# GNN layer in raw Bass: pre-layer-norm node path, windowed one-hot segment sum over sorted edges, split-precision MLP, and a guarded wide fallback

A Trainium2 kernel in raw Bass, reviewed for correctness before it was run.

## The reference

~~~python
import numpy as np
import jax
import jax.numpy as jnp
def _softmax(x, axis=-1):
    return jax.nn.softmax(x, axis=axis)
def _gelu(x):
    return jax.nn.gelu(x, approximate=True)
def _silu(x):
    return jax.nn.silu(x)
def _sigmoid(x):
    return jax.nn.sigmoid(x)
def _layernorm(x, axis=-1, eps=1e-05):
    m = jnp.mean(x, axis=axis, keepdims=True)
    v = jnp.var(x, axis=axis, keepdims=True)
    return (x - m) / jnp.sqrt(v + eps)
def _scatter_add(tgt, idx, src, axis=0):
    return tgt.at[idx].add(src)
def _segment_sum(src, seg, n):
    return jax.ops.segment_sum(src, seg, n)
kernel_name = 'mk_gnn_preln_d1_gnn_r8_a14c38'
def setup_inputs(seed: int=0):
    np.random.seed(seed)
    _w = jnp.asarray
    def _rec_inputs():
        import jax
        import jax.numpy as jnp
        _gk = jax.random.key(seed)
        x = -0.000202 + 1 * jax.random.normal(jax.random.fold_in(_gk, 1), (6250, 128), jnp.float32)
        _s = jax.random.randint(jax.random.fold_in(_gk, 2), (50000,), 0, 6250, jnp.int32)
        _d = jax.random.randint(jax.random.fold_in(_gk, 3), (50000,), 0, 6250, jnp.int32)
        _loop = jnp.arange(6250, dtype=jnp.int32)
        src = jnp.concatenate([_s, _d, _loop])
        dst = jnp.concatenate([_d, _s, _loop])
        _o = jnp.argsort(dst, stable=True)
        src = src[_o]
        dst = dst[_o]
        edge_attr_128 = -8.16379e-05 + 0.999858 * jax.random.normal(jax.random.fold_in(_gk, 12), (106250, 128), jnp.float32)
        return (x, src, dst, edge_attr_128)
    x, src, dst, edge_attr_128 = _rec_inputs()
    def _L0_gnn_setup():
        import jax, jax.numpy as jnp
        import numpy as np
        N_NODES = 6250
        N_EDGES = 100000
        F_X = 128
        F_E = 128
        HIDDEN = 512
        F_OUT = 128
        key = jax.random.key(seed)
        k1, k2, k3, k4, k5, k6 = jax.random.split(key, 6)
        nodes = jax.random.normal(k1, (N_NODES, F_X), dtype=jnp.float32)
        edge_attr = jax.random.normal(k2, (N_EDGES, F_E), dtype=jnp.float32)
        senders = jax.random.randint(k3, (N_EDGES,), 0, N_NODES, dtype=jnp.int32)
        receivers = jax.random.randint(k4, (N_EDGES,), 0, N_NODES, dtype=jnp.int32)
        W1 = jax.random.normal(k5, (F_E + F_X, HIDDEN), dtype=jnp.float32) * (1.0 / np.sqrt(F_E + F_X))
        b1 = jnp.zeros((HIDDEN,), dtype=jnp.float32)
        W2 = jax.random.normal(k6, (HIDDEN, F_OUT), dtype=jnp.float32) * (1.0 / np.sqrt(HIDDEN))
        b2 = jnp.zeros((F_OUT,), dtype=jnp.float32)
        return {'nodes': nodes, 'edge_attr': edge_attr, 'senders': senders, 'receivers': receivers, 'W1': W1, 'b1': b1, 'W2': W2, 'b2': b2}
    _L0_gnn_all = _L0_gnn_setup()
    _L0_gnn_in = {k: v for k, v in _L0_gnn_all.items() if k in ('W1', 'b1', 'W2', 'b2')}
    del _L0_gnn_all
    return {'x': x, 'src': src, 'dst': dst, 'edge_attr_128': edge_attr_128, 'L0_gnn_W1': _L0_gnn_in['W1'], 'L0_gnn_b1': _L0_gnn_in['b1'], 'L0_gnn_W2': _L0_gnn_in['W2'], 'L0_gnn_b2': _L0_gnn_in['b2']}
def reference(x, src, dst, edge_attr_128, L0_gnn_W1, L0_gnn_b1, L0_gnn_W2, L0_gnn_b2):
    import jax
    import jax.numpy as jnp
    def _L0_gnn_ref(nodes, edge_attr, senders, receivers, W1, b1, W2, b2):
        import jax, jax.numpy as jnp
        import numpy as np
        N_NODES = 6250
        N_EDGES = 100000
        F_X = 128
        F_E = 128
        HIDDEN = 512
        F_OUT = 128
        agg = jax.ops.segment_sum(edge_attr, receivers, num_segments=N_NODES)
        x = jnp.concatenate([agg, nodes], axis=1)
        h = jax.nn.relu(x @ W1 + b1)
        return h @ W2 + b2
    h = jnp.maximum(_layernorm(x, axis=-1), 0.0)
    x = x + _L0_gnn_ref(h, edge_attr_128, src, dst, L0_gnn_W1, L0_gnn_b1, L0_gnn_W2, L0_gnn_b2)
    return x
_drawn_inputs = setup_inputs
def setup_inputs(seed=0):
    import zlib
    import numpy as np
    out = dict(_drawn_inputs(seed))
    spreads = {'L0_gnn_b1': (0.0, 0.1), 'L0_gnn_b2': (0.0, 0.1)}
    factors = {}
    for name, (base, spread) in spreads.items():
        noise = np.random.default_rng([zlib.crc32(name.encode()), seed]).standard_normal(out[name].shape)
        drawn = base * np.exp(spread * noise) if base else spread * noise
        out[name] = jnp.asarray(drawn.astype(out[name].dtype))
    for name, factor in factors.items():
        out[name] = (out[name] * factor).astype(out[name].dtype)
    return out
~~~

## The kernel

A first version; none has passed the check yet.

The kernel adds a two-layer MLP over [segment sum of edge features, relu(layernorm(x))] to x, in 25 blocks of 256 nodes. Because dst is sorted, each 384-edge chunk touches a short run of nodes, so a 32-wide one-hot matmul sums it and the result is transposed and added into aggT at a base read from a register. The hidden layer runs in fp32r with hi/lo splits, and five engines are pipelined by hand-written semaphores. A flag computed from the data selects a dense 512-wide pass if a chunk leaves its window or strays too far from its expected place.

~~~python
from contextlib import ExitStack
import concourse.bass as bass
from concourse import mybir
P = 128
F32 = mybir.dt.float32
F32R = mybir.dt.float32r
I32 = mybir.dt.int32
ALU = mybir.AluOpType
ACT = mybir.ActivationFunctionType
AX_X = mybir.AxisListType.X
G = 3
CHUNK = P * G
W = 32
TILES = 4
ROUND = TILES * CHUNK
RING = 8
HOTS = 8
BLOCK = 2 * P
SLACK = 3 * CHUNK
WIDE = 512
CLEARS = 8
def graph_layer(nc, x, dst, edge_attr, W1, b1, W2, b2, out):
    N, F = x.shape
    E = edge_attr.shape[0]
    H = W1.shape[1]
    HT = H // P
    MEAN = E // N
    FULL = E // CHUNK
    REST = E - FULL * CHUNK
    GR = 7
    KREST = REST // GR
    NR = FULL // TILES
    NROUNDS = NR + 1
    NB = -(-N // BLOCK)
    NLAST = N - (NB - 1) * BLOCK
    NWIDE = -(-(N + W) // WIDE)
    CC = FULL - 2 * P
    assert F == P and H == HT * P and HT == 4 and E == MEAN * N
    assert FULL % TILES == 0 and REST == KREST * GR and 0 < KREST <= P and 0 < CC <= P
    assert NLAST % 2 == 0 and NB % 2 == 1
    def rounds_by(b):
        if b >= NB - 1:
            return NROUNDS
        need = MEAN * BLOCK * (b + 1) + SLACK
        return min(-(-need // ROUND), NR)
    for b in range(NB - 1):
        assert ROUND * rounds_by(b) - SLACK >= MEAN * BLOCK * (b + 1) or rounds_by(b) == NROUNDS
    ROUNDS = [list(range(rounds_by(b - 1) if b else 0, rounds_by(b))) for b in range(NB)]
    assert max(len(r) for r in ROUNDS) <= 4
    def chunks_of(r):
        return [FULL] if r == NR else list(range(r * TILES, (r + 1) * TILES))
    def chunks_by(b):
        return min(rounds_by(b) * TILES, FULL) + (rounds_by(b) == NROUNDS)
    def width(b):
        return NLAST // 2 if isinstance(b, int) and b == NB - 1 else P
    with ExitStack() as ctx:
        def sb(name, shape, dt=F32):
            return ctx.enter_context(nc.sbuf_tensor(name, shape, dt))
        def sem(name):
            return ctx.enter_context(nc.semaphore(name))
        edges = sb("edges", [P, RING, TILES * G * F])
        aggT = sb("aggT", [P, NWIDE * WIDE])
        hT_hi = sb("hT_hi", [P, N], F32R)
        hT_lo = sb("hT_lo", [P, N], F32R)
        xs = sb("xs", [P, NB, 2 * F])
        onehot = sb("onehot", [P, HOTS, TILES * G, W])
        relA = sb("relA", [P, CHUNK])
        relB = sb("relB", [P, CHUNK])
        relC = sb("relC", [CC, CHUNK])
        relD = sb("relD", [1, REST])
        relT = sb("relT", [P, FULL, G])
        relT_rest = sb("relT_rest", [P, GR])
        colA = sb("colA", [P, 8])
        colB = sb("colB", [P, 8])
        colC = sb("colC", [CC, 8])
        colD = sb("colD", [1, 8])
        limit = sb("limit", [P, 3])
        base_tab = sb("base_tab", [1, NROUNDS * TILES], I32)
        over = sb("over", [1, 2])
        flag = sb("flag", [1, 1], I32)
        iota = sb("iota", [P, WIDE])
        ident = sb("ident", [P, P])
        sums = sb("sums", [P, 2, 4 * F])
        w1 = sb("w1", [P, 2, H])
        w1_hi = sb("w1_hi", [P, 2, H], F32R)
        w1_lo = sb("w1_lo", [P, 2, H], F32R)
        agg_hi = sb("agg_hi", [P, 2, BLOCK], F32R)
        agg_lo = sb("agg_lo", [P, 2, BLOCK], F32R)
        w2 = sb("w2", [P, HT, F])
        b1_row = sb("b1_row", [HT, P])
        b1_col = sb("b1_col", [P, HT])
        b2_all = sb("b2_all", [P, F])
        negmean = sb("negmean", [P, 2, 2])
        squares = sb("squares", [P, 2, 2])
        var = sb("var", [P, 2, 2])
        rstd = sb("rstd", [P, 2, 2])
        shift = sb("shift", [P, 2, 2])
        power = sb("power", [P, 2])
        xn = sb("xn", [P, 2, 2, F])
        hidden = [sb(f"hidden{i}", [P, HT, BLOCK]) for i in range(2)]
        outrow = sb("outrow", [P, 2, 2 * F])
        early = [h[:, :, :].rearrange("p t n -> p (t n)").bitcast(I32) for h in hidden]
        dstA = early[0][:, 0:CHUNK]
        dstB = early[0][:, CHUNK:2 * CHUNK]
        dstC = early[1][0:CC, 0:CHUNK]
        dstD = early[1][0:1, CHUNK:CHUNK + REST]
        iota_i = outrow[:, :, :].rearrange("p a n -> p (a n)").bitcast(I32)
        limit_i = early[0][:, 2 * CHUNK:2 * CHUNK + 3]
        wide_dst = w1[:, 0, 0:GR]
        wide_base = w1[:, 0, GR:GR + NWIDE]
        wide_hot = edges[:, 1:4, :].rearrange("p a b -> p (a b)")
        scratch = edges[:, 4, 0:CHUNK]
        bank = [ctx.enter_context(nc.psum_tensor(f"bank{i}", [P, 512], F32)) for i in range(8)]
        sums_ps = bank[0]
        turn_ps = bank[1]
        tr_ps = bank[2]
        hid_ps = bank[3:5]
        out_ps = bank[5]
        row_ps = bank[6]
        misc_ps = bank[7]
        dst_landed = [sem(f"dst_landed{i}") for i in range(4)]
        x_first_landed = sem("x_first_landed")
        x_landed = [sem(f"x_landed{i}") for i in range(4)]
        x_last_landed = sem("x_last_landed")
        b1_landed = sem("b1_landed")
        b2_landed = sem("b2_landed")
        w1_landed = sem("w1_landed")
        w2_landed = sem("w2_landed")
        edges_landed = [sem(f"edges_landed{i}") for i in range(RING)]
        const_step = sem("const_step")
        ident_ready = sem("ident_ready")
        limit_ready = sem("limit_ready")
        iota_i_ready = sem("iota_i_ready")
        iota_ready = sem("iota_ready")
        agg_cleared = sem("agg_cleared")
        rel_ready = sem("rel_ready")
        rel_turned = sem("rel_turned")
        rel_copied = sem("rel_copied")
        bases_turned = sem("bases_turned")
        bases_ready = sem("bases_ready")
        overrun_ready = sem("overrun_ready")
        overrun_turned = sem("overrun_turned")
        flag_ready = sem("flag_ready")
        onehot_ready = sem("onehot_ready")
        round_summed = sem("round_summed")
        sums_copied = sem("sums_copied")
        sums_turned = sem("sums_turned")
        agg_added = sem("agg_added")
        means_ready = sem("means_ready")
        squares_ready = sem("squares_ready")
        var_ready = sem("var_ready")
        pow_ready = sem("pow_ready")
        rstd_ready = sem("rstd_ready")
        xn_ready = sem("xn_ready")
        residual_ready = sem("residual_ready")
        b1_ready = sem("b1_ready")
        w1_hi_ready = sem("w1_hi_ready")
        w1_ready = sem("w1_ready")
        agg_hi_ready = sem("agg_hi_ready")
        agg_lo_ready = sem("agg_lo_ready")
        h_turned = sem("h_turned")
        hT_hi_ready = sem("hT_hi_ready")
        hT_lo_ready = sem("hT_lo_ready")
        hidden_summed = sem("hidden_summed")
        hidden_ready = sem("hidden_ready")
        out_summed = sem("out_summed")
        out_added = sem("out_added")
        stored = [sem(f"stored{i}") for i in range(2)]
        vec_step = sem("vec_step")
        wide_rel_ready = sem("wide_rel_ready")
        wide_turned = sem("wide_turned")
        wide_copied = sem("wide_copied")
        wide_landed = sem("wide_landed")
        wide_dst_ready = sem("wide_dst_ready")
        wide_hot_ready = sem("wide_hot_ready")
        wide_summed = sem("wide_summed")
        wide_added = sem("wide_added")
        rounds_v = edge_attr[0:FULL * CHUNK, :].rearrange("(r t p g) f -> p r t (g f)", p=P, g=G, t=TILES)
        chunks_v = edge_attr[0:FULL * CHUNK, :].rearrange("(c p g) f -> p c (g f)", p=P, g=G)
        rest_v = edge_attr[FULL * CHUNK:E, :].rearrange("(p g) f -> p (g f)", g=GR)
        x_v = x[0:(NB - 1) * BLOCK, :].rearrange("(b p j) f -> p b (j f)", p=P, j=2)
        x_last_v = x[(NB - 1) * BLOCK:N, :].rearrange("(p j) f -> p (j f)", j=2)
        out_v = out[0:(NB - 1) * BLOCK, :].rearrange("(b p j) f -> p b (j f)", p=P, j=2)
        out_last_v = out[(NB - 1) * BLOCK:N, :].rearrange("(p j) f -> p (j f)", j=2)
        block = ctx.enter_context(nc.Block())
        @block.sync
        def _(sp):
            def load(r):
                if r >= RING:
                    sp.wait_ge(round_summed, r - RING + 1)
                slot = r % RING
                if r == NR:
                    sp.dma_start(edges[0:KREST, slot, 0:GR * F], rest_v).then_inc(edges_landed[slot], 16)
                else:
                    sp.dma_start(edges[:, slot, :].rearrange("p (t n) -> p t n", t=TILES),
                                 rounds_v[:, r, :, :]).then_inc(edges_landed[slot], 16)
            def load_x(b):
                if b - 3 >= 4:
                    sp.wait_ge(x_landed[b % 4], 16 * ((b - 3) // 4))
                sp.dma_start(xs[:, b, :], x_v[:, b, :]).then_inc(x_landed[b % 4], 16)
            def store(n, par, b):
                sp.wait_ge(out_added, n + 1)
                w = width(b)
                if w == P:
                    sp.dma_start(out_v[:, bass.ds(b, 1), :], outrow[:, par:par + 1, :]).then_inc(stored[par], 16)
                else:
                    sp.dma_start(out_last_v, outrow[0:w, par, :]).then_inc(stored[par], 16)
            sp.dma_start(dstA[:, :], dst[0:P * CHUNK].rearrange("(c e) -> c e", e=CHUNK)).then_inc(dst_landed[0], 16)
            load(0)
            sp.dma_start(dstB[:, :], dst[P * CHUNK:2 * P * CHUNK].rearrange("(c e) -> c e", e=CHUNK)
                         ).then_inc(dst_landed[1], 16)
            sp.dma_start(dstC[:, :], dst[2 * P * CHUNK:FULL * CHUNK].rearrange("(c e) -> c e", e=CHUNK)
                         ).then_inc(dst_landed[2], 16)
            sp.dma_start(dstD[:, :], dst[FULL * CHUNK:E].rearrange("(a e) -> a e", a=1)).then_inc(dst_landed[3], 16)
            for r in range(1, RING):
                load(r)
            for k in range(NB):
                if 3 <= k + 3 < NB - 1:
                    load_x(k + 3)
                if k >= 3:
                    store(k - 3, (k - 3) % 2, k - 3)
                for r in ROUNDS[k]:
                    if r + RING < NROUNDS:
                        load(r + RING)
            for b in range(NB - 3, NB):
                store(b, b % 2, b)
            sp.wait_ge(stored[0], 16 * (NB // 2 + 1))
            sp.wait_ge(stored[1], 16 * (NB // 2))
            sp.wait_ge(flag_ready, 1)
            again = sp.value_load(flag[0:1, 0:1], min_val=0, max_val=1)
            with sp.If(again > 0):
                with sp.Fori(0, FULL) as c:
                    sp.wait_ge(wide_summed, c * NWIDE + 1)
                    sp.dma_start(edges[:, 0:1, 0:G * F], chunks_v[:, bass.ds(c, 1), :]).then_inc(wide_landed, 16)
                sp.wait_ge(wide_summed, FULL * NWIDE + 1)
                sp.dma_start(edges[0:KREST, 0, 0:GR * F], rest_v).then_inc(wide_landed, 16)
                with sp.Fori(0, NB - 1) as b:
                    store(NB + b, 0, b)
                store(2 * NB - 1, 0, NB - 1)
                sp.wait_ge(stored[0], 16 * (NB // 2 + 1 + NB))
        @block.gpsimd
        def _(pool):
            def spread(b):
                w, par = width(b), b % 2
                pool.wait_ge(squares_ready, b + 1)
                nc.gpsimd.tensor_scalar(var[0:w, par, :], squares[0:w, par, :], 1.0 / F, 1e-5, ALU.mult,
                                        ALU.add).then_inc(var_ready, 1)
                pool.wait_ge(var_ready, b + 1)
                nc.gpsimd.tensor_tensor(rstd[0:w, par, :], var[0:w, par, :], power[0:w, :], ALU.pow).then_inc(pow_ready, 1)
                pool.wait_ge(pow_ready, b + 1)
                nc.gpsimd.tensor_tensor(shift[0:w, par, :], negmean[0:w, par, :], rstd[0:w, par, :],
                                        ALU.mult).then_inc(rstd_ready, 1)
            nc.gpsimd.memset(ident[:, :], 0.0).then_inc(const_step, 1)
            nc.gpsimd.iota(iota_i[:, 0:WIDE], [[1, WIDE]], base=0, channel_multiplier=0).then_inc(iota_i_ready, 1)
            for i in range(3):
                nc.gpsimd.iota(limit_i[:, i:i + 1], [[0, 1]], base=i * P * CHUNK - SLACK,
                               channel_multiplier=CHUNK).then_inc(const_step, 1)
            nc.gpsimd.memset(power[:, :], -0.5).then_inc(const_step, 1)
            pool.wait_ge(const_step, 5)
            nc.gpsimd.affine_select(out=ident[:, :], in_=ident[:, :], compare_op=ALU.not_equal, fill=1.0,
                                    base=0, pattern=[[-1, P]], channel_multiplier=1).then_inc(ident_ready, 1)
            nc.gpsimd.tensor_copy(limit[:, :], limit_i[:, :]).then_inc(limit_ready, 1)
            n = NWIDE * WIDE // CLEARS
            for i in range(CLEARS):
                nc.gpsimd.memset(aggT[:, i * n:(i + 1) * n], 0.0).then_inc(agg_cleared, 1)
                if i < 2:
                    spread(i)
            for b in range(2, NB):
                spread(b)
        @block.scalar
        def _(act):
            act.dma_start(xs[:, 0:3, :], x_v[:, 0:3, :]).then_inc(x_first_landed, 16)
            act.dma_start(w1[:, :, :], W1.rearrange("(t p) h -> p t h", p=P)).then_inc(w1_landed, 16)
            act.dma_start(b1_row[:, :], b1.rearrange("(t p) -> t p", p=P)).then_inc(b1_landed, 16)
            act.dma_start(b2_all[:, :], b2.partition_broadcast(P)).then_inc(b2_landed, 16)
            act.dma_start(w2[:, :, :], W2.rearrange("(t p) f -> p t f", p=P)).then_inc(w2_landed, 16)
            act.dma_start(xs[0:NLAST // 2, NB - 1, :], x_last_v).then_inc(x_last_landed, 16)
            def means(b):
                w, par = width(b), b % 2
                if b < 3:
                    act.wait_ge(x_first_landed, 16)
                elif b == NB - 1:
                    act.wait_ge(x_last_landed, 16)
                else:
                    act.wait_ge(x_landed[b % 4], 16 * ((b - 3) // 4 + 1))
                if b >= 2:
                    act.wait_ge(h_turned, b - 1)
                for j in range(2):
                    ins = nc.scalar.activation(xn[0:w, par, j, :], xs[0:w, b, j * F:(j + 1) * F], ACT.Copy,
                                               scale=-1.0 / F, accum_out=negmean[0:w, par, j:j + 1])
                ins.then_inc(means_ready, 1)
            def sum_squares(b):
                w, par = width(b), b % 2
                act.wait_ge(means_ready, b + 1)
                for j in range(2):
                    ins = nc.scalar.activation(xn[0:w, par, j, :], xs[0:w, b, j * F:(j + 1) * F], ACT.Square,
                                               bias=negmean[0:w, par, j:j + 1], accum_out=squares[0:w, par, j:j + 1])
                ins.then_inc(squares_ready, 1)
            def normalise(b):
                w, par = width(b), b % 2
                act.wait_ge(rstd_ready, b + 1)
                for j in range(2):
                    ins = nc.scalar.activation(xn[0:w, par, j, :], xs[0:w, b, j * F:(j + 1) * F], ACT.Relu,
                                               bias=shift[0:w, par, j:j + 1], scale=rstd[0:w, par, j:j + 1])
                ins.then_inc(xn_ready, 1)
            def h_out(b):
                w = width(b)
                act.wait_ge(h_turned, b + 1)
                nc.scalar.activation(hT_hi[:, b * BLOCK:b * BLOCK + 2 * w], tr_ps[:, 0:2 * w],
                                     ACT.Copy).then_inc(hT_hi_ready, 1)
            def copy_sums(k):
                act.wait_ge(round_summed, rounds_by(k))
                if k >= 2:
                    act.wait_ge(sums_turned, k - 1)
                rows, n = (W, F) if k == NB - 1 else (P, len(ROUNDS[k]) * F)
                nc.scalar.activation(sums[0:rows, k % 2, 0:n], sums_ps[0:rows, 0:n], ACT.Copy).then_inc(sums_copied, 1)
            def round_agg(n, par, b, added):
                w = width(b)
                act.wait_ge(agg_added, added)
                if isinstance(n, int) and n >= 2:
                    act.wait_ge(hidden_summed, 2 * n - 2)
                nc.scalar.activation(agg_hi[:, par, 0:2 * w].rearrange("f (j p) -> f j p", j=2),
                                     aggT[:, bass.ds(b * BLOCK, 2 * w)].rearrange("f (p j) -> f j p", j=2),
                                     ACT.Copy).then_inc(agg_hi_ready, 1)
            def relu(n, par, b):
                w = width(b)
                for t in range(HT):
                    if t % 2 == 0:
                        act.wait_ge(hidden_summed, 2 * n + t // 2 + 1)
                    if t == 0 and not (isinstance(n, int) and n < 2):
                        act.wait_ge(out_summed, n - 1)
                    nc.scalar.activation(hidden[par][:, t, 0:2 * w],
                                         hid_ps[t // 2][:, (t % 2) * 2 * w:(t % 2 + 1) * 2 * w], ACT.Relu,
                                         bias=b1_col[:, t:t + 1]).then_inc(hidden_ready, 1)
            act.wait_ge(iota_i_ready, 1)
            nc.scalar.activation(iota[:, :], iota_i[:, 0:WIDE], ACT.Copy).then_inc(iota_ready, 1)
            means(0)
            sum_squares(0)
            normalise(0)
            means(1)
            sum_squares(1)
            normalise(1)
            act.wait_ge(w1_landed, 16)
            nc.scalar.activation(w1_hi[:, :, :], w1[:, :, :], ACT.Copy).then_inc(w1_hi_ready, 1)
            for k in range(NB):
                h_out(k)
                if k + 2 < NB:
                    means(k + 2)
                if k >= 1:
                    round_agg(k - 1, (k - 1) % 2, k - 1, chunks_by(k - 1))
                if k + 2 < NB:
                    sum_squares(k + 2)
                copy_sums(k)
                if k + 2 < NB:
                    normalise(k + 2)
                if k == 0:
                    act.wait_ge(rel_turned, 3)
                    nc.scalar.activation(b1_col[:, :], misc_ps[:, 96:96 + HT], ACT.Copy).then_inc(b1_ready, 1)
                    act.wait_ge(b1_ready, 1)
                if k >= 1:
                    relu(k - 1, (k - 1) % 2, k - 1)
            round_agg(NB - 1, (NB - 1) % 2, NB - 1, FULL + 1)
            relu(NB - 1, (NB - 1) % 2, NB - 1)
            act.wait_ge(flag_ready, 1)
            again = act.value_load(flag[0:1, 0:1], min_val=0, max_val=1)
            with act.If(again > 0):
                act.wait_ge(wide_added, FULL * NWIDE + NWIDE)
                def again_block(b):
                    act.wait_ge(stored[0], 16 * (NB // 2 + 1 + b))
                    round_agg(NB + b, 0, b, FULL + 1)
                    relu(NB + b, 0, b)
                with act.Fori(0, NB - 1) as b:
                    again_block(b)
                again_block(NB - 1)
        @block.vector
        def _(dve):
            links = [0]
            def link(ins):
                links[0] += 1
                ins.then_inc(vec_step, 1)
                dve.wait_ge(vec_step, links[0])
            def build(r):
                if r >= HOTS:
                    dve.wait_ge(round_summed, r - HOTS + 1)
                slot = r % HOTS
                if r == NR:
                    hot, of, p = onehot[0:KREST, slot, 0:GR, :], relT_rest[0:KREST, :], KREST
                else:
                    hot, p = onehot[:, slot, :, :], P
                    of = relT[:, r * TILES:(r + 1) * TILES, :].rearrange("p c g -> p (c g)")
                n = of.shape[-1]
                nc.vector.tensor_tensor(hot, of.unsqueeze(2).to_broadcast([p, n, W]),
                                        iota[0:p, 0:W].unsqueeze(1).to_broadcast([p, n, W]),
                                        ALU.is_equal).then_inc(onehot_ready, 1)
            def add_b2(b):
                w = width(b)
                dve.wait_ge(xn_ready, b + 1)
                if b == 0:
                    dve.wait_ge(b2_landed, 16)
                r = xs[0:w, b, :].rearrange("p (j f) -> p j f", j=2)
                nc.vector.tensor_tensor(r, r, b2_all[0:w, :].unsqueeze(1).to_broadcast([w, 2, F]),
                                        ALU.add).then_inc(residual_ready, 1)
            def rest_of_h(b):
                w = width(b)
                dve.wait_ge(hT_hi_ready, b + 1)
                cols = slice(b * BLOCK, b * BLOCK + 2 * w)
                nc.vector.tensor_tensor(hT_lo[:, cols], tr_ps[:, 0:2 * w], hT_hi[:, cols].bitcast(F32),
                                        ALU.subtract).then_inc(hT_lo_ready, 1)
            def rest_of_agg(n, par, b):
                w = width(b)
                dve.wait_ge(agg_hi_ready, n + 1)
                split = lambda t: t.rearrange("f (j p) -> f j p", j=2)
                nc.vector.tensor_tensor(split(agg_lo[:, par, 0:2 * w]),
                                        aggT[:, bass.ds(b * BLOCK, 2 * w)].rearrange("f (p j) -> f j p", j=2),
                                        split(agg_hi[:, par, 0:2 * w].bitcast(F32)), ALU.subtract).then_inc(agg_lo_ready, 1)
            def finish(n, par, b):
                w = width(b)
                dve.wait_ge(out_summed, n + 1)
                if isinstance(n, int):
                    dve.wait_ge(residual_ready, n + 1)
                    if n >= 2:
                        dve.wait_ge(stored[par], 16 * (n // 2))
                nc.vector.tensor_tensor(outrow[0:w, par, :], out_ps[0:w, 0:2 * F],
                                        xs[0:w, bass.ds(b, 1), :].rearrange("p b f -> p (b f)"),
                                        ALU.add).then_inc(out_added, 1)
            def add_sums(k):
                dve.wait_ge(sums_turned, k + 1)
                for i, r in enumerate(ROUNDS[k]):
                    cs = chunks_of(r)
                    _, bases = nc.values_load_multi_w_load_instructions(
                        base_tab[0:1, r * TILES:r * TILES + len(cs)], engines=[dve.engine], min_val=0,
                        max_val=N - 1, skip_runtime_bounds_check_because="clamped when written")
                    for j, c in enumerate(cs):
                        if c:
                            dve.wait_ge(agg_added, c)
                        win = aggT[:, bass.ds(bases[j], W)]
                        at = i * F + j * W
                        nc.vector.tensor_tensor(win, turn_ps[:, at:at + W], win, ALU.add).then_inc(agg_added, 1)
            def relative(i, d, col, rel):
                dve.wait_ge(dst_landed[i], 16)
                link(nc.vector.tensor_copy(col[:, 0:1], d[:, 0:1]))
                nc.vector.tensor_scalar(rel[:, :], d[:, :], col[:, 0:1], None, ALU.subtract).then_inc(rel_ready, 1)
            def turned_ab(i, done, first=0, last=P):
                nc.vector.tensor_copy(
                    relT[:, i * P + first:i * P + last, :].rearrange("p c g -> p g c"),
                    hid_ps[i][:, 0:G * P].rearrange("p (g c) -> p g c", c=P)[:, :, first:last]).then_inc(done, 1)
            def turned_cd(done):
                nc.vector.tensor_copy(relT[:, 2 * P:FULL, :].rearrange("p c g -> p g c"),
                                      misc_ps[:, 0:G * CC].rearrange("p (g c) -> p g c", c=CC)).then_inc(done, 1)
                nc.vector.tensor_copy(relT_rest[0:KREST, :], misc_ps[0:KREST, 64:64 + GR]).then_inc(done, 1)
            def overrun(col, rel, lim):
                link(nc.vector.tensor_reduce(col[:, 1:2], rel[:, :], AX_X, ALU.max))
                link(nc.vector.tensor_reduce(col[:, 2:3], rel[:, :], AX_X, ALU.min))
                if lim is None:
                    link(nc.vector.tensor_scalar(col[:, 3:4], col[:, 0:1], float(-MEAN), float(FULL * CHUNK - SLACK),
                                                 ALU.mult, ALU.add))
                else:
                    link(nc.vector.scalar_tensor_tensor(col[:, 3:4], col[:, 0:1], float(-MEAN), lim, ALU.mult, ALU.add))
                link(nc.vector.scalar_tensor_tensor(col[:, 4:5], col[:, 2:3], -1.0, col[:, 3:4], ALU.mult, ALU.max))
                nc.vector.scalar_tensor_tensor(col[:, 5:6], col[:, 1:2], float(-(W - 1)), col[:, 4:5], ALU.add,
                                               ALU.max).then_inc(overrun_ready, 1)
            relative(0, dstA, colA, relA)
            dve.wait_ge(rel_turned, 1)
            turned_ab(0, rel_copied, 0, 4 * TILES)
            dve.wait_ge(rel_copied, 1)
            dve.wait_ge(iota_ready, 1)
            for r in ROUNDS[0]:
                build(r)
            turned_ab(0, rel_copied, 4 * TILES, P)
            relative(1, dstB, colB, relB)
            relative(2, dstC, colC, relC)
            relative(3, dstD, colD, relD)
            dve.wait_ge(w1_hi_ready, 1)
            nc.vector.tensor_tensor(w1_lo[:, :, :], w1[:, :, :], w1_hi[:, :, :].bitcast(F32),
                                    ALU.subtract).then_inc(w1_ready, 1)
            for k in range(NB):
                if k >= 1:
                    if k == 1:
                        dve.wait_ge(agg_cleared, CLEARS)
                    add_sums(k - 1)
                rest_of_h(k)
                if k >= 1:
                    rest_of_agg(k - 1, (k - 1) % 2, k - 1)
                if k >= 3:
                    finish(k - 3, (k - 3) % 2, k - 3)
                if k == 0:
                    dve.wait_ge(rel_turned, 2)
                    turned_ab(1, rel_copied)
                    dve.wait_ge(rel_turned, 3)
                    turned_cd(rel_copied)
                    dve.wait_ge(bases_turned, 1)
                    nc.vector.tensor_scalar(base_tab[:, 0:FULL], row_ps[0:1, 0:FULL], 0.0, float(N - 1), ALU.max,
                                            ALU.min).then_inc(bases_ready, 1)
                    nc.vector.tensor_scalar(base_tab[:, FULL:FULL + 1], colD[:, 0:1], 0.0, float(N - 1), ALU.max,
                                            ALU.min).then_inc(bases_ready, 1)
                    add_b2(0)
                    dve.wait_ge(rel_copied, 5)
                    dve.wait_ge(bases_ready, 2)
                if k + 1 < NB:
                    for r in ROUNDS[k + 1]:
                        build(r)
                    add_b2(k + 1)
                if k == 2:
                    dve.wait_ge(limit_ready, 1)
                    overrun(colA, relA, limit[:, 0:1])
                if k == 3:
                    overrun(colB, relB, limit[:, 1:2])
                if k == 4:
                    overrun(colC, relC, limit[0:CC, 2:3])
                    overrun(colD, relD, None)
                if k == 7:
                    dve.wait_ge(overrun_turned, 1)
                    nc.vector.tensor_reduce(over[:, 0:1], row_ps[0:1, 0:FULL], AX_X, ALU.max)
                    dve.wait_ge(overrun_ready, 4)
                    link(nc.vector.tensor_copy(over[:, 1:2], colD[:, 5:6]))
                    link(nc.vector.tensor_reduce(colD[:, 6:7], over[:, :], AX_X, ALU.max))
                    nc.vector.tensor_scalar(flag[:, :], colD[:, 6:7], 0.0, None, ALU.is_gt).then_inc(flag_ready, 1)
            add_sums(NB - 1)
            finish(NB - 3, (NB - 3) % 2, NB - 3)
            rest_of_agg(NB - 1, (NB - 1) % 2, NB - 1)
            finish(NB - 2, (NB - 2) % 2, NB - 2)
            finish(NB - 1, (NB - 1) % 2, NB - 1)
            dve.wait_ge(flag_ready, 1)
            again = dve.value_load(flag[0:1, 0:1], min_val=0, max_val=1)
            with dve.If(again > 0):
                dve.wait_ge(round_summed, NROUNDS)
                for n, (col, rel) in enumerate(((colA, relA), (colB, relB), (colC, relC), (colD, relD))):
                    p, e = rel.shape
                    hot = scratch[0:p, 0:e]
                    nc.vector.tensor_scalar(hot, rel[:, :], 0.0, None, ALU.is_lt).then_inc(wide_rel_ready, 1)
                    nc.vector.tensor_scalar(col[:, 7:8], col[:, 0:1], 1.0, None, ALU.add).then_inc(wide_rel_ready, 1)
                    dve.wait_ge(wide_rel_ready, 4 * n + 2)
                    nc.vector.scalar_tensor_tensor(hot, rel[:, :], float(W), hot, ALU.is_ge,
                                                   ALU.max).then_inc(wide_rel_ready, 1)
                    dve.wait_ge(wide_rel_ready, 4 * n + 3)
                    nc.vector.scalar_tensor_tensor(rel[:, :], rel[:, :], col[:, 7:8], hot, ALU.add,
                                                   ALU.mult).then_inc(wide_rel_ready, 1)
                    dve.wait_ge(wide_rel_ready, 4 * n + 4)
                for j in range(NWIDE):
                    nc.vector.memset(wide_base[:, j:j + 1], float(j * WIDE + 1)).then_inc(wide_rel_ready, 1)
                dve.wait_ge(wide_turned, 1)
                turned_ab(0, wide_copied)
                turned_ab(1, wide_copied)
                turned_cd(wide_copied)
                dve.wait_ge(wide_copied, 4)
                dve.wait_ge(wide_rel_ready, 16 + NWIDE)
                def wide(c, of, p, g):
                    with dve.Fori(0, NWIDE) as j:
                        n = c * NWIDE + j
                        dve.wait_ge(wide_added, n)
                        nc.vector.tensor_scalar(wide_dst[0:p, 0:g], of, wide_base[0:p, bass.ds(j, 1)], None,
                                                ALU.subtract).then_inc(wide_dst_ready, 1)
                        dve.wait_ge(wide_dst_ready, n + 1)
                        dve.wait_ge(wide_summed, n + 1)
                        nc.vector.tensor_tensor(wide_hot[0:p, 0:g * WIDE].rearrange("p (g w) -> p g w", w=WIDE),
                                                wide_dst[0:p, 0:g].unsqueeze(2).to_broadcast([p, g, WIDE]),
                                                iota[0:p, :].unsqueeze(1).to_broadcast([p, g, WIDE]),
                                                ALU.is_equal).then_inc(wide_hot_ready, 1)
                        dve.wait_ge(wide_summed, n + 2)
                        win = aggT[:, bass.ds(j * WIDE, WIDE)]
                        nc.vector.tensor_tensor(win, sums_ps[:, :], win, ALU.add).then_inc(wide_added, 1)
                with dve.Fori(0, FULL) as c:
                    wide(c, relT[:, bass.ds(c, 1), :].rearrange("p c g -> p (c g)"), P, G)
                wide(FULL, relT_rest[0:KREST, :], KREST, GR)
                with dve.Fori(0, NB - 1) as b:
                    rest_of_agg(NB + b, 0, b)
                    finish(NB + b, 0, b)
                rest_of_agg(2 * NB - 1, 0, NB - 1)
                dve.wait_ge(out_summed, 2 * NB)
                nc.vector.tensor_tensor(outrow[0:NLAST // 2, 0, :], out_ps[0:NLAST // 2, 0:2 * F],
                                        xs[0:NLAST // 2, NB - 1, :], ALU.add).then_inc(out_added, 1)
        @block.tensor
        def _(pe):
            def turn_ab(i, rel):
                for g in range(G):
                    ins = nc.tensor.transpose(hid_ps[i][:, g * P:(g + 1) * P], rel[:, g:CHUNK:G], ident[:, :])
                return ins
            def turn_cd():
                for g in range(G):
                    nc.tensor.transpose(misc_ps[:, g * CC:(g + 1) * CC], relC[:, g:CHUNK:G], ident[0:CC, 0:CC])
                for g in range(GR):
                    ins = nc.tensor.transpose(misc_ps[0:KREST, 64 + g:65 + g], relD[0:1, g:REST:GR], ident[0:1, 0:1])
                return ins
            def turn_columns(i):
                nc.tensor.transpose(row_ps[0:1, 0:P], colA[:, i:i + 1], ident[:, :])
                nc.tensor.transpose(row_ps[0:1, P:2 * P], colB[:, i:i + 1], ident[:, :])
                return nc.tensor.transpose(row_ps[0:1, 2 * P:FULL], colC[:, i:i + 1], ident[0:CC, 0:CC])
            def sum_rounds(k):
                if k >= 1:
                    pe.wait_ge(sums_copied, k)
                for i, r in enumerate(ROUNDS[k]):
                    slot, hots = r % RING, r % HOTS
                    cols = slice(i * F, (i + 1) * F)
                    pe.wait_ge(edges_landed[slot], 16 * (r // RING + 1))
                    pe.wait_ge(onehot_ready, r + 1)
                    if r == NR:
                        for g in range(GR):
                            ins = nc.tensor.matmul(sums_ps[0:W, cols], onehot[0:KREST, hots, g, :],
                                                   edges[0:KREST, slot, g * F:(g + 1) * F], start=(g == 0),
                                                   stop=(g == GR - 1))
                    else:
                        for g in range(G):
                            for t in range(TILES):
                                e = t * G + g
                                ins = nc.tensor.matmul(sums_ps[t * W:(t + 1) * W, cols], onehot[:, hots, e, :],
                                                       edges[:, slot, e * F:(e + 1) * F], start=(g == 0),
                                                       stop=(g == G - 1))
                    ins.then_inc(round_summed, 1)
            def turn_sums(k):
                pe.wait_ge(sums_copied, k + 1)
                if k >= 1:
                    pe.wait_ge(agg_added, chunks_by(k - 1))
                rows = W if k == NB - 1 else P
                for i in range(len(ROUNDS[k])):
                    ins = nc.tensor.transpose(turn_ps[:, i * F:i * F + rows], sums[0:rows, k % 2, i * F:(i + 1) * F],
                                              ident[0:rows, 0:rows])
                ins.then_inc(sums_turned, 1)
            def turn_x(b):
                w, par = width(b), b % 2
                pe.wait_ge(xn_ready, b + 1)
                if b >= 1:
                    pe.wait_ge(hT_lo_ready, b)
                for j in range(2):
                    ins = nc.tensor.transpose(tr_ps[:, j * w:(j + 1) * w], xn[0:w, par, j, :], ident[0:w, 0:w])
                ins.then_inc(h_turned, 1)
            def layer1(n, par, b):
                w = width(b)
                pe.wait_ge(agg_lo_ready, n + 1)
                for t in range(HT):
                    if t % 2 == 0 and not (isinstance(n, int) and n == 0):
                        pe.wait_ge(hidden_ready, (n - 1) * HT + t + 2)
                    o = hid_ps[t // 2][:, (t % 2) * 2 * w:(t % 2 + 1) * 2 * w]
                    cols = slice(t * P, (t + 1) * P)
                    here = bass.ds(b * BLOCK, 2 * w)
                    products = ((w1_hi, 1, hT_hi[:, here]), (w1_hi, 1, hT_lo[:, here]), (w1_lo, 1, hT_hi[:, here]),
                                (w1_hi, 0, agg_hi[:, par, 0:2 * w]), (w1_hi, 0, agg_lo[:, par, 0:2 * w]),
                                (w1_lo, 0, agg_hi[:, par, 0:2 * w]))
                    for i, (wt, half, v) in enumerate(products):
                        ins = nc.tensor.matmul(o, wt[:, half, cols], v, start=(i == 0), stop=(i == 5))
                    if t % 2 == 1:
                        ins.then_inc(hidden_summed, 1)
            def layer2(n, par, b):
                w = width(b)
                if not (isinstance(n, int) and n == 0):
                    pe.wait_ge(out_added, n)
                for j in range(2):
                    for t in range(HT):
                        if j == 0:
                            pe.wait_ge(hidden_ready, n * HT + t + 1)
                        ins = nc.tensor.matmul(out_ps[0:w, j * F:(j + 1) * F], hidden[par][:, t, j * w:(j + 1) * w],
                                               w2[:, t, :], start=(t == 0), stop=(t == HT - 1))
                ins.then_inc(out_summed, 1)
            pe.wait_ge(ident_ready, 1)
            pe.wait_ge(rel_ready, 1)
            turn_ab(0, relA).then_inc(rel_turned, 1)
            turn_x(0)
            for k in range(NB):
                sum_rounds(k)
                if k == 0:
                    pe.wait_ge(rel_ready, 2)
                    turn_ab(1, relB).then_inc(rel_turned, 1)
                    pe.wait_ge(rel_ready, 4)
                    pe.wait_ge(b1_landed, 16)
                    nc.tensor.transpose(misc_ps[:, 96:96 + HT], b1_row[:, :], ident[0:HT, 0:HT])
                    turn_cd().then_inc(rel_turned, 1)
                    turn_columns(0).then_inc(bases_turned, 1)
                if k == 1:
                    pe.wait_ge(w1_ready, 1)
                    pe.wait_ge(rel_copied, 5)
                if k >= 1:
                    layer1(k - 1, (k - 1) % 2, k - 1)
                if k == 2:
                    pe.wait_ge(w2_landed, 16)
                if k >= 2:
                    layer2(k - 2, (k - 2) % 2, k - 2)
                turn_sums(k)
                if k + 1 < NB:
                    turn_x(k + 1)
                if k == 6:
                    pe.wait_ge(overrun_ready, 4)
                    pe.wait_ge(bases_ready, 1)
                    turn_columns(5).then_inc(overrun_turned, 1)
            layer2(NB - 2, (NB - 2) % 2, NB - 2)
            layer1(NB - 1, (NB - 1) % 2, NB - 1)
            layer2(NB - 1, (NB - 1) % 2, NB - 1)
            pe.wait_ge(flag_ready, 1)
            again = pe.value_load(flag[0:1, 0:1], min_val=0, max_val=1)
            with pe.If(again > 0):
                pe.wait_ge(wide_rel_ready, 16)
                pe.wait_ge(out_added, NB)
                turn_ab(0, relA)
                turn_ab(1, relB)
                turn_cd().then_inc(wide_turned, 1)
                pe.wait_ge(wide_copied, 4)
                nc.tensor.transpose(row_ps[0:1, 0:P], colA[:, 0:1], ident[:, :]).then_inc(wide_summed, 1)
                def wide(c, kp, gs):
                    with pe.Fori(0, NWIDE) as j:
                        n = c * NWIDE + j
                        pe.wait_ge(wide_landed, 16 * (c + 1))
                        pe.wait_ge(wide_hot_ready, n + 1)
                        for g in range(gs):
                            ins = nc.tensor.matmul(sums_ps[:, :], edges[0:kp, 0, g * F:(g + 1) * F],
                                                   wide_hot[0:kp, g * WIDE:(g + 1) * WIDE], start=(g == 0),
                                                   stop=(g == gs - 1))
                        ins.then_inc(wide_summed, 1)
                with pe.Fori(0, FULL) as c:
                    wide(c, P, G)
                wide(FULL, KREST, GR)
                with pe.Fori(0, NB - 1) as b:
                    layer1(NB + b, 0, b)
                    layer2(NB + b, 0, b)
                layer1(2 * NB - 1, 0, NB - 1)
                layer2(2 * NB - 1, 0, NB - 1)
_INS = ["x", "dst", "edge_attr_128", "L0_gnn_W1", "L0_gnn_b1", "L0_gnn_W2", "L0_gnn_b2"]
def kernel(**inputs):
    import numpy as _np
    import concourse.bacc as _bacc
    from concourse import mybir as _mybir
    from concourse.bass_utils import run_bass_kernel_spmd as _run
    nc = _bacc.Bacc("TRN2", target_bir_lowering=False, num_devices=1)
    arrays, args = {}, []
    for name in _INS:
        a = _np.ascontiguousarray(inputs[name])
        arrays[f"in_{name}"] = a
        args.append(nc.dram_tensor(f"in_{name}", a.shape, _mybir.dt.from_np(a.dtype), kind="ExternalInput").ap())
    out = nc.dram_tensor("out_rows", inputs["x"].shape, F32, kind="ExternalOutput").ap()
    graph_layer(nc, *args, out)
    r = _run(nc, [arrays], core_ids=[0])
    return r.results[0]["out_rows"]
~~~

## The check

The check is the build for the chip, then a run in the instruction-level simulator with its race detector on. The run must end, and the outputs must be finite and agree with the reference within bounds. The ways it can end:

A. it passes
B. a data race: two accesses to the same memory (SBUF, PSUM or DRAM) that nothing orders, a PSUM bank conflict among them
C. a semaphore race: a wait that different increments can meet, or an increment or clear that is not ordered with a wait and can change what the wait sees
D. deadlock or hang: instructions wait on each other for ever, whether the build finds the cycle, the simulator stops, or the run times out
E. NaN or inf turns up in an output or on the way
F. wrong values: finite, but they differ from the reference by more than the check allows
G. a read of memory that was never written or still holds another tile's data, or an access out of bounds
H. the build refuses the kernel: no space, an operand or instruction that the hardware rules do not allow, or a check of the builder such as low-precision accumulation
I. the chip stops the program with an error

## The review, before the run

Sizes: N=6250, E=106250, MEAN=17, FULL=276, REST=266=38·7, NR=69, NROUNDS=70, NB=25, NLAST=106, NWIDE=13, CC=20. All asserts hold. ROUNDS begins 0–3, 4–6, 7–9, and the last entry is [69].

**Space.** The SBUF tensors sum to about 212,450 bytes per partition. With 32-byte rounding that is about 212,740, against about 212,800 usable. It fits, with little to spare. PSUM is exactly eight banks.

**Segment sum.** `rounds_v` places edge ((r·4+t)·128+p)·3+g. The strided transposes `rel[:, g:CHUNK:G]` give the matching relT[p,c,g]. Four groups are open in one bank, but in different quadrants (`sums_ps[t * W:(t + 1) * W, cols]`). The Trainium skill's PSUM page makes the zero region bank × written quadrants, so these groups do not clear one another.

**Window and flag.** A chunk spans about 23 nodes against 32. SLACK is 1152 edges against a drift of about 158 standard deviation. The flag should be 0, so the wide path must build but is not entered.

**aggT.** Pool clears it and DVE waits `agg_cleared, CLEARS`. Adds are chained by `dve.wait_ge(agg_added, c)`. ACT reads after `chunks_by(k-1)`, and DVE's `rest_of_agg` waits for ACT before the next adds. The largest window end is 6281, below 6656.

**Counts.**
- rel_copied reaches 1+1+1+2=5, as waited.
- const_step reaches 5, bases_ready 2 and overrun_ready 4.
- agg_added reaches 277, equal to `FULL + 1`.
- stored reaches 13 and 12 stores, as waited.
- x_landed for b is load (b-3)//4+1 on its semaphore, with one load in flight.

**Reuse in flight.**
- An edge slot is reloaded after round r-8 (`round_summed, r - RING + 1`), and onehot follows the same distance.
- sums waits `sums_turned, k - 1`. The agg_hi and agg_lo pair waits hidden_summed 2n-2. hidden waits out_summed n-1. outrow waits stored.
- xn and negmean wait h_turned b-1. rstd and shift are protected because squares_ready b+1 follows normalise(b-2) on ACT.
- dst staged in `hidden` is consumed before rel_turned 3, which layer1(0) needs through rel_copied. `limit_i` is read on Pool before the memsets whose count gates add_sums(0), hence relu(0).
- iota_i in outrow is read before the first `finish`.

**Deadlock.** PE iteration k needs DVE k's add_sums(k-1) and ACT k's round_agg(k-1), which need only PE k-1. PE's `sums_copied, k + 1` follows its own sum_rounds(k). SP's store(k-3) needs layer2(k-3) from PE k-1, and edges are loaded two blocks ahead. Pool's spread(0) and spread(1) wait on nothing that the memsets hold up. No cycle was found, including the tail after the loop.

**PSUM banks.** hid_ps signals only after both halves of a bank are written and is rewritten only after both relus. tr_ps is read by ACT, then by DVE through hT_hi_ready. turn_ps, out_ps and row_ps have one reader each.

The exception is misc_ps, which deserves the least trust. ACT's `nc.scalar.activation(b1_col[:, :], misc_ps[:, 96:96 + HT], ACT.Copy)` and DVE's `turned_cd(rel_copied)` both wait only for rel_turned 3, so two engines may read that bank together. The bytes are disjoint and both only read, so there is no byte-level race. The skill's PSUM page counts read against read on one bank and quadrant as a collision, so a detector with that rule would report it. A one-wait fix orders them.

**Layout and numerics.** Column j·w+p stands for node 2p+j in both hT and the rearranged agg. The W1 halves match the [agg, nodes] order. Every fp32r operand is written as fp32r. Three products per half leave only the lo·lo term. Variance is centred, with eps inside the power.

**Uninitialised reads.** The last block uses 53 partitions throughout. The rest chunk uses 38 partitions and 32 rows. Only base_tab columns 0–276 are read, and all of them are written.

**Build.** Pool `ALU.pow`, register-valued waits and the positional argument orders are unverified but used consistently.

Chances: A 52%, B 24%, C 2%, D 4%, E 2%, F 4%, G 2%, H 9%, I 1%.
Forecast: A

## The result

The version failed with a data race.

~~~text
PsumBankConflict: PSUM bank conflict (core 0): Activation READ(bank7) and the earlier DVE READ(bank7) both use PSUM bank 7, partitions 0-31, and nothing orders them: the earlier instruction is DVE instruction #19 and engine Activation is only synchronized with DVE instructions through #14. Two engines may not access one 2048-byte PSUM bank within the same 32-partition quadrant at the same time, reads included and whether or not their bytes overlap (here partitions 0-37 on DVE and 0-127 on Activation): the bank is one single-ported RAM per partition and the hardware does not arbitrate. On trn2 the NEFF runs to completion and NRT reports TRAINIUM_NC_ERROR_TYPE_PSUM_COLLISION (NRT_EXEC_COMPLETED_WITH_ERR, code 1004), a colliding read can return corrupted data and a colliding Activation or DVE write is mostly dropped; measured for every pairing of a PE write, an Activation read or write and a DVE read or write in one block, clean across quadrants and across banks. Order the two with a semaphore wait, or put them on different banks. (neuron-cc's scheduler fences such pairs, in a pass concourse does not run; Tile serializes the accesses to each PSUM bank.)
Prior Instruction I-1228 : DVE TensorCopy out=[dt.float32@relT_rest_set:[[7, 38], [1, 7]]] in=[dt.float32@bank7_set+64:[[512, 38], [1, 7]]]  update:S[rel_copied]++1
Current Instruction I-544 : ACT Activation wait:S[rel_turned]>=3 out=[dt.float32@b1_col_set:[[4, 128], [1, 4]]] in=[dt.float32@bank7_set+96:[[512, 128], [1, 4]], 0, 1, 0] func=ActivationFunctionType.Copy  update:S[b1_ready]++1
~~~

## The repair

A later version passed the same check. Against the failing version:

~~~diff
--- before.py
+++ after.py
@@ -355,6 +355,7 @@
                     normalise(k + 2)
                 if k == 0:
                     act.wait_ge(rel_turned, 3)
+                    act.wait_ge(rel_copied, 5)
                     nc.scalar.activation(b1_col[:, :], misc_ps[:, 96:96 + HT], ACT.Copy).then_inc(b1_ready, 1)
                     act.wait_ge(b1_ready, 1)
                 if k >= 1:
~~~

## Why

The fault is two engines reading `misc_ps`, which is `bank[7]`, with the same starting condition and nothing between them.

PE fills three areas of that bank in its k == 0 trip. The `b1_row` transpose writes columns 96–99. `turn_cd()` then writes columns 0–59 (G·CC = 3·20) and 64–70 (GR = 7). Its last transpose carries `rel_turned` to 3.

Two consumers wait for that value:
- DVE: `dve.wait_ge(rel_turned, 3)`, then `turned_cd(rel_copied)`, which copies columns 0–59 to `relT` and 64–70 to `relT_rest`.
- ACT: `act.wait_ge(rel_turned, 3)`, then `nc.scalar.activation(b1_col[:, :], misc_ps[:, 96:96 + HT], ACT.Copy)`.

Both are ordered after PE, but neither after the other.

The tool's numbers can be counted from the DVE code, starting at 1:
- `relative(0)` issues 1–2, and the first `turned_ab(0, ...)` is 3.
- The four builds of ROUNDS[0] are 4–7, and the second `turned_ab(0, ...)` is 8.
- `relative(1)`, `relative(2)` and `relative(3)` are 9–14.
- `w1_lo` is 15, `rest_of_h(0)` 16 and `turned_ab(1, rel_copied)` 17.
- The two copies of `turned_cd` are 18 and 19.

Instruction #19 is therefore the `relT_rest` copy, as the printed operand confirms. Instruction #14 is the last subtraction in `relative(3)`, which brings `rel_ready` to 4.

PE waits `pe.wait_ge(rel_ready, 4)` before `turn_cd()`, so ACT's wait on `rel_turned` reaches DVE only through #14. ACT's wait on `round_summed` in `copy_sums(0)` reaches only the builds, through #7. Nothing ACT has waited for covers #18 or #19.

The bytes are disjoint and both accesses are reads. The conflict is over the bank: DVE used partitions 0–37 and ACT 0–127, so they share the first quadrant, which the tool names as partitions 0–31, and also partitions 32–37 of the second.

The repair is the single line `act.wait_ge(rel_copied, 5)` before the ACT copy. `rel_copied` gets one increment from each of the two `turned_ab(0, rel_copied, ...)` calls, one from `turned_ab(1, ...)` and two from `turned_cd`. That makes five in all, since the wide pass increments `wide_copied` instead, so the value 5 can be met only after both `misc_ps` reads have completed. This is a real order between the two accesses and does not merely silence the check.

The line adds no cycle. To reach #19, DVE needs from ACT `iota_ready` and `w1_hi_ready`, both given before the loop, and `hT_hi_ready` 1, given in `h_out(0)` earlier in the same trip; from PE it needs `rel_turned` 3. None of these depends on `b1_col`. The existing `act.wait_ge(rel_turned, 3)` is now implied, because DVE waits for it before #18.

The diff holds nothing else, and the later version passed. The evidence does not show whether the two reads overlapped in time in the simulated run; the tool objects to the missing order. The wide fallback, which rewrites `misc_ps`, is not known to have been entered in either run.

## On a chip

It could do harm on a chip whenever the two reads overlap in time. The Trainium skill's PSUM page reports a ScalarE read against a VectorE read on one bank and quadrant, disjoint columns included, as raising the collision error (status 1004) and mostly returning wrong data, which here could spoil `b1_col`, `relT` or `relT_rest`. No chip run is shown, so whether the timing here makes them meet is open.

## The review in hindsight

The review found the exact pair, both lines and the shared wait, called `misc_ps` the place of least trust, and said one wait would fix it. It then forecast A at 52% against B at 24%, so it named the cause but chose another letter.

The step that went wrong is the weighing. "The bytes are disjoint and both only read, so there is no byte-level race" is true as written, and the next sentence rightly cited the rule that counts reads on one bank and quadrant as a collision. But "so a detector with that rule would report it" left open whether the check applies the rule, although the check's own outcome B lists "a PSUM bank conflict among them".

The code had already settled the missing order. Following ACT's waits back through `pe.wait_ge(rel_ready, 4)` ends at `relative(3)`, which DVE issues before `turned_cd`. With no order and a measured hardware rule against the pair, B should have led.

The other PSUM clearances were consistent with the result, since the one-line repair passed.

## What to carry to other kernels

When several small results are packed into one PSUM bank, list every engine that reads it, and order those readers against each other as well as after the PE write. Disjoint columns and read-only use are no defence: the unit is the bank within a 32-partition quadrant. Waiting for the same semaphore value puts no order between the two engines it releases. Make one wait for a count that cannot be reached before the other's last read has completed, or give them different banks.
